# A change to a kernel

A Trainium2 kernel in raw Bass. Each change is traced through the code before it is run; then its result is given, and at the end why.

## The inputs

From the reference program:

~~~python
kernel_name = 'mk_xattn_ffn_d1_seqx_r4_ab06d1'
~~~

The reference program's inputs, by name, type and shape:

~~~text
x: float32 [4, 1024, 256]
ctx_1024: float32 [4, 64, 256]
mask_Bx1xSxS2_ik1: int32 [4, 1, 1024, 64]
L0_xattn_Wq: float32 [256, 256]
L0_xattn_bq: float32 [256]
L0_xattn_Wk: float32 [256, 16]
L0_xattn_bk: float32 [16]
L0_xattn_Wv: float32 [256, 16]
L0_xattn_bv: float32 [16]
L0_xattn_Wo: float32 [256, 256]
L0_xattn_bo: float32 [256]
L0_ffn_mix_kernel: float32 [3, 256]
L0_ffn_W1: float32 [9, 256, 64]
L0_ffn_b1: float32 [9, 64]
L0_ffn_W2: float32 [9, 64, 256]
L0_ffn_b2: float32 [9, 256]
L0_ffn_Wo1: float32 [256, 64]
L0_ffn_bo1: float32 [64]
L0_ffn_Wo2: float32 [64, 9]
L0_ffn_bo2: float32 [9]
L0_ffn_gamma: float32 [256]
L0_ffn_beta: float32 [256]
~~~

## The kernel

This version passes the check below. Parts that the changes do not touch are left out, as marked.

~~~python
from contextlib import ExitStack
import numpy as np
import concourse.bass as bass
from concourse import mybir
F32 = mybir.dt.float32
F32R = mybir.dt.float32r
BF16 = mybir.dt.bfloat16
I32 = mybir.dt.int32
ALU = mybir.AluOpType
ACT = mybir.ActivationFunctionType
AX = mybir.AxisListType
P = 128
B, S, D = 4, 1024, 256
SK = 64
H, DK = 16, 16
NPATH, DM = 9, 64
CH = 512
NJ = S // CH
NT = CH // P
KD = D // P
NPAIR = H // 2
NM = 5
EPS = 1e-5
MASKED = -float(2.0 ** 100)
C_ID = 0
C_IB = C_ID + P
C_D4 = C_IB + P // 2
C_D2 = C_D4 + 4 * SK
C_MI = C_D2 + 2 * SK
C_SM = C_MI + CH // 2
C_E = C_SM + 2 * P // 2
C_BC = C_E + NPAIR * 32
C_VM = C_BC + KD * NT * P
C_IO = C_VM + 32
C_N = C_IO + NPATH
def as_bf16(ones, word=0x3F80):
    return np.where(ones, word, 0).astype(np.uint16).view(np.float32)
def max_column(h):
    return h % 8 // 4 * 8 + h // 8 * 4 + h % 4
# ... lines 40 to 60 left out
def layer_program(nc, x, ctx, mask, Wq, bq, Wk, bk, Wv, bv, Wo, bo, mixk, W1, b1, W2, b2,
                  Wo1, bo1, Wo2, bo2, gamma, beta, consts, out):
    with ExitStack() as stack:
        def sb(name, shape, dt=F32):
            return stack.enter_context(nc.sbuf_tensor(name, shape, dt))
        def sem(name):
            return stack.enter_context(nc.semaphore(name))
# ... lines 68 to 92 left out
        def ln_buffers(n):
            return (sb(f"st{n}", [P, NT, 2, 3]), sb(f"su{n}", [P, NT, 3]), sb(f"dm{n}", [P, NT]), sb(f"mu{n}", [P, NT]),
                    sb(f"va{n}", [P, NT]), sb(f"vb{n}", [P, NT]), sb(f"ve{n}", [P, NT]), sb(f"rs{n}", [P, NT]))
# ... lines 96 to 137 left out
        ps = stack.enter_context(nc.psum_tensor("ps", [P, 8, CH], F32))
# ... lines 139 to 142 left out
        def bf16_bank(bank):
            return ps[:, bank, 0:CH // 2].bitcast(BF16)
# ... lines 145 to 162 left out
        s_xTp, s_xTh, s_xTl = sem("xT_in_psum"), sem("xT_hi"), sem("xT_lo")
        s_qp, s_q, s_qr = sem("q_in_psum"), sem("q_copied"), sem("q_rounded")
        s_sn, s_mx = sem("scores_for_max"), sem("max_taken")
        s_nmh, s_nm = sem("negmax_hi"), sem("negmax_split")
        s_nTp, s_nT = sem("negmaxT_in_psum"), sem("negmaxT_copied")
        s_st, s_e = sem("scoresT_in_psum"), sem("exp_done")
        s_o, s_dn, s_osb = sem("pv_in_psum"), sem("denominators_in_psum"), sem("pv_copied")
        s_rd, s_bc, s_oT = sem("denominators_inverted"), sem("inverse_spread"), sem("attn_normalised")
        s_wo, s_x1 = sem("wo_in_psum"), sem("x1_done")
        s_x2p, s_x2T = sem("x2T_in_psum"), sem("x2T_copied")
        s_early1, s_early2, s_early, s_earlyh = sem("early_one_term"), sem("early_two_terms"), sem("early_mixed"), sem("early_hi")
# ... lines 174 to 184 left out
        def at(b, per_row, n):
            return b * per_row + n
# ... lines 187 to 189 left out
        def quarter(g):
            return slice(32 * g, 32 * g + 32)
        def half_rows(a):
            return slice(64 * a, 64 * a + 64)
        def banks_for_max(n, f):
            return (6, 2) if n and not f else (2, 4)
        def row_broadcast(vec, n, parts=P):
            return vec.rearrange("(o n) -> o n", o=1).broadcast_to([parts, n])
        NFA, NFV, NU = NM, NM + 3, 2 * NM + 3
        class Path:
            def __init__(self, filled, read_by_act, read_by_dve, hi_done, lo_done):
                self.s_f, self.s_fa, self.s_fv, self.s_hh, self.s_hl = filled, read_by_act, read_by_dve, hi_done, lo_done
            def filled(self, b, j, use):
                return self.count(b, j, NU, self.uses.index(use) + 1)
            def read_by_act(self, b, j, n):
                return self.count(b, j, NFA, n)
            def read_by_dve(self, b, j, n):
                return self.first + self.count(b, j, NFV, n)
        class Usual(Path):
# ... lines 209 to 212 left out
            def count(self, b, j, per, n):
                return at(b, NJ * per, j * per + n)
            def bank(self, j, use):
                return 6 + (j * NU + self.uses.index(use)) % 2
            def h(self, m, rows=slice(0, P)):
                return hs[rows, m, :]
            def selected(self, m, r):
                return hs[0:r, m, :] if m < 4 else h4s[0:r, :]
            def hi(self, m, r):
                return hmh[0:r, m, :]
            def lo(self, m, r):
                return hml[0:r, m, :]
            def x(self, k):
                return xh2f[:, k, :]
        class Last(Path):
# ... lines 228 to 232 left out
            def count(self, b, j, per, n):
                return n
            def bank(self, j, use):
                return self.banks[use]
            def h(self, m, rows=slice(0, P)):
                return e[rows, m, :]
            def selected(self, m, r):
                return e[0:r, m, :] if m < 4 else e[0:r, 5, :]
            def hi(self, m, r):
                return lhh[0:r, m, :] if m < 4 else xTh[0:r, 0, :]
            def lo(self, m, r):
                return qr[0:r, m, :] if m < KD else lhl[0:r, m - KD, :] if m < 4 else xTl[0:r, 0, :]
            def x(self, k):
                return xh2[:, 1, k, :]
        usual, last = Usual(s_f, s_fa, s_fv, s_hh, s_hl), Last(s_lf, s_lfa, s_lfv, s_lhh, s_lhl)
        last_y = xin[:, 1]
        def rows_of(m):
            return P if m < 4 else DM + NPATH
        block = stack.enter_context(nc.Block())
        @block.sync
        def _(sp):
            def load(dst, src, s):
                sp.dma_start(dst, src).then_inc(s, 16)
# ... lines 256 to 265 left out
            def store(b, j):
                sp.wait_ge(s_yo, 1 + at(b, NJ, j + 1))
                sp.dma_start(outr[:, b, j], y[:, :, :]).then_inc(s_out[j], 16)
# ... lines 269 to 307 left out
        def _(pe):
            def two_pass(out_, lhs, rhs):
                for i in range(2):
                    for k in range(KD):
                        nc.tensor.matmul(out_, lhs[i](k), rhs(k), start=(i == 0 and k == 0), stop=False)
            def third_pass(out_, lhs, rhs):
                for k in range(KD):
                    mm = nc.tensor.matmul(out_, lhs(k), rhs(k), start=False, stop=(k == KD - 1))
                return mm
            def context_transposed():
                pe.wait_ge(s_ident, 16)
                pe.wait_ge(s_ctx, 16)
                for b in range(B):
                    for k in range(KD):
                        i = (k * B + b) * SK
                        mm = nc.tensor.transpose(ps[:, 3, i:i + SK], ctx_in[:, b, k * P:(k + 1) * P], ident[0:SK, 0:SK])
                mm.then_inc(s_setup_pe, 1)
# ... lines 325 to 331 left out
            def values():
                for b in range(B):
                    for k in range(KD):
                        mm = nc.tensor.matmul(ps[:, 1, b * DK:(b + 1) * DK], ctxT[:, k, b, :, :], wv[:, k, :],
                                              start=(k == 0), stop=(k == KD - 1))
                mm.then_inc(s_setup_pe, 1)
            def t1(b, j, bank, mask_bank=2):
                pe.wait_ge(s_mb, at(b, NJ, j + 1))
                if mask_bank == 2:
                    pe.wait_ge(s_mx, at(b, NJ * NT, j * NT))
                else:
                    pe.wait_ge(s_setup_v, 4)
                for k in range(NT):
                    mm = nc.tensor.transpose(bf16_bank(mask_bank)[:, k * P:(k + 1) * P], mb[:, k, :, :], ident_b)
                mm.then_inc(s_mTp, 1)
                pe.wait_ge(s_ln1, at(b, NJ, j + 1))
                if mask_bank == 2:
                    pe.wait_ge(s_nT, at(b, NJ, j))
                pe.wait_ge(s_q, at(b, NJ * KD, j * KD))
                pe.wait_ge(s_qr, at(b, NJ, j))
                for c in range(KD):
                    if bank == 0:
                        pe.wait_ge(s_x2T, at(b, NJ * KD, (j - 2) * KD + c + 1))
                    for k in range(NT):
                        mm = nc.tensor.transpose(ps[:, bank + c, k * P:(k + 1) * P], xh1[:, k, c * P:(c + 1) * P], ident)
                    mm.then_inc(s_xTp, 1)
            def wq(b, j, bank):
                pe.wait_ge(s_xTl, at(b, NJ, j + 1))
                if bank == 0:
                    pe.wait_ge(s_x2T, at(b, NJ * KD, (j - 1) * KD))
                for m in range(KD):
                    ms = slice(m * P, (m + 1) * P)
                    two_pass(ps[:, bank + m, :], (lambda k: wqh[:, k, ms], lambda k: wql[:, k, ms]), lambda k: xTh[:, k, :])
                    third_pass(ps[:, bank + m, :], lambda k: wqh[:, k, ms], lambda k: xTl[:, k, :]).then_inc(s_qp, 1)
            def scores_for_max(b, j, k, banks):
                if k == 0:
                    pe.wait_ge(s_qr, at(b, NJ, j + 1))
                    pe.wait_ge(s_km, at(b, 3, 1))
                    pe.wait_ge(s_mT, at(b, NJ, j + 1))
                if banks[k % 2] == 2 and k < 2:
                    pe.wait_ge(s_rd, at(b, NJ, j))
                if banks[k % 2] == 4 and k < 2:
                    pe.wait_ge(s_oT, at(b, NJ, j))
                if banks[k % 2] == 6 and k < 2:
                    pe.wait_ge(s_q, at(b, NJ * KD, (j + 1) * KD))
                if k >= 2:
                    pe.wait_ge(s_mx, at(b, NJ * NT, j * NT + k - 1))
                ks = slice(k * P, (k + 1) * P)
                bank = banks[k % 2]
                for a in range(2):
                    r = half_rows(a)
                    nc.tensor.matmul(ps[:, bank + a, :], mT[r, j, ks], mask_ident[r, :], start=True, stop=False)
                for m in range(KD):
                    for a in range(2):
                        r = half_rows(a)
                        mm = nc.tensor.matmul(ps[:, bank + a, m * 256:(m + 1) * 256], qr[r, m, ks], kmx[r, :],
                                              start=False, stop=(m == KD - 1))
                mm.then_inc(s_sn, 1)
            def negmax_transposed(b, j, bank, n):
                pe.wait_ge(s_nm, at(b, NJ, j + 1))
                if n:
                    pe.wait_ge(s_q, at(b, NJ * KD, (j + 1) * KD))
                if bank == 0 and n:
                    pe.wait_ge(s_x1, at(b, 2 * NJ, 2 * j))
                for k in range(NT):
                    mm = nc.tensor.transpose(bf16_bank(bank)[:, k * P:(k + 1) * P], nm[:, k, :, :], ident_b)
                mm.then_inc(s_nTp, 1)
            def scores_transposed(b, j, t, front):
                if t == 0:
                    if front:
                        pe.wait_ge(s_mT, at(b, NJ, j + 2))
                    pe.wait_ge(s_q, at(b, NJ * KD, (j + 1) * KD))
                    pe.wait_ge(s_km, at(b, 3, 2))
                    pe.wait_ge(s_mx, at(b, NJ * NT, (j + 1) * NT))
                for g in range(4):
                    if t and g % 2 == 0:
                        pe.wait_ge(s_e, at(b, NJ * 4, j * 4 + g // 2 + 1))
                    nc.tensor.matmul(ps[:, 2 + g, :], kst[quarter(g), :], q[quarter(g), t, :], start=True, stop=False)
                for g in (0, 2, 1, 3):
                    r = half_rows(g // 2)
                    nc.tensor.matmul(ps[:, 2 + g, :], mask_ident[r, 0:P], mT[r, j, :], start=False, stop=False)
                if t == 0:
                    pe.wait_ge(s_nT, at(b, NJ, j + 1))
                for g in range(4):
                    nc.tensor.matmul(ps[:, 2 + g, :], max_rows[quarter(g), t * P:(t + 1) * P], nmT[quarter(g), :],
                                     start=False, stop=True).then_inc(s_st, 1)
            def pv(b, j, front, f):
                pe.wait_ge(s_km, at(b, 3, 3))
                if front and f:
                    pe.wait_ge(s_q, at(b, NJ * KD, (j + 2) * KD))
                    pe.wait_ge(s_qr, at(b, NJ, j + 2))
                else:
                    pe.wait_ge(s_x2T, at(b, NJ * KD, j * KD))
                for half in range(2):
                    pe.wait_ge(s_e, at(b, NJ * 4, j * 4 + 2 * half + 2))
                    for p in range(4):
                        mm = nc.tensor.matmul(ps[32 * p:32 * p + 32, half, :], vd[:, :], e[:, 4 * half + p, :],
                                              start=True, stop=True)
                mm.then_inc(s_o, 1)
                for p in range(NPAIR):
                    for k in range(NT):
                        mm = nc.tensor.matmul(ps[32 * k:32 * k + 32, 2, 0:P], cst[:, C_E + 32 * p:C_E + 32 * p + 32],
                                              e[:, p, k * P:(k + 1) * P], start=(p == 0), stop=(p == NPAIR - 1))
                mm.then_inc(s_dn, 1)
            def spread(b, j):
                pe.wait_ge(s_rd, at(b, NJ, j + 1))
                for c in range(KD):
                    for k in range(NT):
                        w = C_BC + (c * NT + k) * P
                        mm = nc.tensor.matmul(ps[:, 4 + c, k * P:(k + 1) * P], cst[:, w:w + P], rD[:, :],
                                              start=True, stop=True)
                mm.then_inc(s_bc, 1)
            def project_out(b, j, tiles):
                if tiles[0] == 0:
                    pe.wait_ge(s_osb, at(b, NJ, j + 1))
                    pe.wait_ge(s_oT, at(b, NJ, j + 1))
                for k in tiles:
                    for c in range(KD):
                        mm = nc.tensor.matmul(ps[:, k // 2, (k % 2) * D:(k % 2 + 1) * D], osb[:, c, k * P:(k + 1) * P],
                                              wo[:, c, :], start=(c == 0), stop=(c == KD - 1))
                mm.then_inc(s_wo, 1)
            def t2(b, j, front):
                if front:
                    pe.wait_ge(s_nT, at(b, NJ, j + 2))
                pe.wait_ge(s_ln2, at(b, NJ, j + 1))
                for c in range(KD):
                    for k in range(NT):
                        mm = nc.tensor.transpose(ps[:, c, k * P:(k + 1) * P], xh2[:, j, k, c * P:(c + 1) * P], ident)
                    mm.then_inc(s_x2p, 1)
            def take_slot(b, j, use, L):
                if L is last:
                    if use == "h4":
                        pe.wait_ge(s_x2T, at(b, NJ * KD, NJ * KD))
                        pe.wait_ge(s_oT, at(b, NJ, NJ))
                    elif use[:3] == "rep":
                        pe.wait_ge(L.s_fa, min(int(use[3]) + 2, NFA))
                    elif use == "w2a":
                        pe.wait_ge(L.s_fv, 1)
                    elif use == "w2b":
                        pe.wait_ge(L.s_fv, 2)
                else:
                    before = j * NU + L.uses.index(use) - 2
                    if before < 0:
                        pe.wait_ge(L.s_fv, L.read_by_dve(b, 0, 0))
                    else:
                        act = L.by_act[before % NU]
                        reads = sum(L.by_act[i % NU] == act for i in range(before + 1))
                        if act:
                            pe.wait_ge(L.s_fa, at(b, NJ * NFA, reads))
                        else:
                            pe.wait_ge(L.s_fv, L.first + at(b, NJ * NFV, reads))
                return ps[:, L.bank(j, use), :]
            def w1(b, j, m, L=usual):
                o = take_slot(b, j, f"h{m}", L)
                js, ms = slice(j * CH, (j + 1) * CH), slice(m * P, (m + 1) * P)
                pe.wait_ge(s_xmh, at(b, NJ * KD, (j + 1) * KD))
                two_pass(o, (lambda k: w1h[:, k, ms], lambda k: w1l[:, k, ms]), lambda k: xmh[:, k, js])
                pe.wait_ge(s_xml, at(b, NJ * KD, (j + 1) * KD))
                third_pass(o, lambda k: w1h[:, k, ms], lambda k: xml[:, k, js]).then_inc(L.s_f, 1)
            def gate(b, j, L=usual):
                o = take_slot(b, j, "gate", L)
                pe.wait_ge(L.s_fa, L.read_by_act(b, j, L.tanh))
                for k in range(NT):
                    mm = nc.tensor.matmul(o[:, k * NPATH:(k + 1) * NPATH], thT[DM:, k * P:(k + 1) * P],
                                          wo2[DM:, :], start=True, stop=True)
                mm.then_inc(L.s_f, 1)
            def rep(b, j, m, L=usual):
# ... lines 499 to 501 left out
                for k in range(NT):
                    ks = slice(k * P, (k + 1) * P)
                    for a in range(2):
                        p = 2 * m + a
                        if p < NPATH:
                            sel = oh[:, k, p:p + 1].broadcast_to([P, DM])
                            mm = nc.tensor.matmul(o[a * DM:(a + 1) * DM, ks], sel, ident_b, start=True, stop=True)
                        else:
                            mm = nc.tensor.matmul(o[DM:DM + NPATH, ks], oh[:, k, 0:NPATH], ident_b,
                                                  start=True, stop=True)
                mm.then_inc(L.s_f, 1)
            def w2_product(b, j, k, terms, L=usual):
                if k % 2 == 0 and terms == "hi":
                    take_slot(b, j, ("w2a", "w2b")[k // 2], L)
                o = ps[:, L.bank(j, ("w2a", "w2b")[k // 2]), (k % 2) * D:(k % 2 + 1) * D]
                ks = slice(k * P, (k + 1) * P)
                for m in range(NM):
                    r = rows_of(m)
                    if terms == "hi":
                        if k == 0:
                            pe.wait_ge(L.s_hh, L.count(b, j, NM, m + 1))
                        nc.tensor.matmul(o, L.hi(m, r)[:, ks], w2h[0:r, m, :], start=(m == 0), stop=False)
                        nc.tensor.matmul(o, L.hi(m, r)[:, ks], w2l[0:r, m, :], start=False, stop=False)
                    else:
                        if k == 0:
                            pe.wait_ge(L.s_hl, L.first + L.count(b, j, NM, m + 1))
                        mm = nc.tensor.matmul(o, L.lo(m, r)[:, ks], w2h[0:r, m, :], start=False, stop=(m == NM - 1))
                if k % 2 == 1 and terms == "lo":
                    mm.then_inc(L.s_f, 1)
            def w2_tiles(b, j, tiles, L=usual):
                for k in tiles:
                    w2_product(b, j, k, "hi", L)
                    w2_product(b, j, k, "lo", L)
            def step(n, front, f, after, late=None):
                banks = banks_for_max(n, f)
                fb = 0 if f else 6
                if n:
                    scores_transposed(*n, 0, front)
                if f:
                    w1(*f, 0)
                    w1(*f, 4)
                    scores_transposed(*n, 1, front)
                if front:
                    wq(*front, fb)
                if n and not f:
                    scores_transposed(*n, 1, front)
                if late:
                    t2(*late, front)
                if not n:
                    values()
                if f:
                    w1(*f, 1)
                    gate(*f)
                if n:
                    pv(*n, front, f)
                if f:
                    w1(*f, 2)
                    w1(*f, 3)
                    rep(*f, 0)
                elif front:
                    scores_for_max(*front, 0, banks)
                    scores_for_max(*front, 1, banks)
                if not n:
                    t1(*after, 6, 1)
                if n:
                    spread(*n)
                if f:
                    rep(*f, 1)
                    if front:
                        scores_for_max(*front, 0, banks)
                    rep(*f, 2)
                    if front:
                        scores_for_max(*front, 1, banks)
                elif front:
                    scores_for_max(*front, 2, banks)
                    scores_for_max(*front, 3, banks)
                if n:
                    project_out(*n, (0, 1))
                if f:
                    rep(*f, 3)
                    if front:
                        scores_for_max(*front, 2, banks)
                    rep(*f, 4)
                if n:
                    project_out(*n, (2, 3))
                if f and front:
                    scores_for_max(*front, 3, banks)
                if f:
                    w2_tiles(*f, (0, 1))
                if front:
                    negmax_transposed(*front, fb if n else 0, n)
                if f:
                    w2_tiles(*f, (2, 3))
                if after and n and not f:
                    t1(*after, 6)
                if n and (f or n[1] == NJ - 1):
                    t2(*n, front)
                if after and f:
                    t1(*after, 0)
            context_transposed()
            keys()
            t1(0, 0, 6)
            pe.wait_ge(s_wqh, 1)
            pe.wait_ge(s_wql, 1)
            pe.wait_ge(s_rows, 16)
            step(None, (0, 0), None, (0, 1))
            pe.wait_ge(s_cst, 16)
            pe.wait_ge(s_wo_in, 32)
            step((0, 0), (0, 1), None, (1, 0))
            step((0, 1), (1, 0), None, (1, 1), (0, 0))
            for done in (s_w1h, s_w1l, s_w2h, s_w2l):
                pe.wait_ge(done, 1)
            with pe.Fori(1, B - 1) as r:
                step((r, 0), (r, 1), (r - 1, 0), (r + 1, 0))
                step((r, 1), (r + 1, 0), (r - 1, 1), (r + 1, 1))
            step((B - 1, 0), (B - 1, 1), (B - 2, 0), None)
            step((B - 1, 1), None, (B - 2, 1), None)
            f0, f1 = (B - 1, 0), (B - 1, 1)
            w1(*f0, 0)
            w1(*f0, 4)
            w1(*f0, 1)
            gate(*f0)
            w1(*f0, 2)
            w1(*f0, 3)
            rep(*f0, 0)
            rep(*f0, 1)
            w1(*f1, 4, last)
            rep(*f0, 2)
            w1(*f1, 0, last)
            rep(*f0, 3)
            w1(*f1, 1, last)
            rep(*f0, 4)
            gate(*f1, last)
            w1(*f1, 2, last)
            w1(*f1, 3, last)
            for m in range(NM):
                rep(*f1, m, last)
            w2_tiles(*f0, range(NT))
            w2_tiles(*f1, range(NT), last)
        @block.scalar
        def _(act):
            def load(dst, src, s):
                act.dma_start(dst, src).then_inc(s, 16)
# ... lines 645 to 651 left out
            def wq_high():
                act.wait_ge(s_wq, 32)
                nc.scalar.activation(wqh[:, :, :], wq32, ACT.Copy).then_inc(s_wqh, 1)
            def split_ffn_weights():
                act.wait_ge(s_wf, 16 * WF_LOADS)
                nc.scalar.activation(w1h[:, :, :], w1_32, ACT.Copy).then_inc(s_w1h, 1)
                nc.scalar.activation(w2h[:, 0:4, :], w2_32[:, 0:4, :], ACT.Copy)
                r = DM + NPATH
                nc.scalar.activation(w2h[0:r, 4, :], w2_32[0:r, 4, :], ACT.Copy).then_inc(s_w2h, 1)
            def copies_t1(b, j, bank, first=False, mask_bank=2):
                act.wait_ge(s_mTp, at(b, NJ, j + 1))
                if not first:
                    act.wait_ge(s_st, at(b, NJ * NPAIR, (j - 1) * NPAIR))
                nc.scalar.activation(mT[:, j, :], bf16_bank(mask_bank), ACT.Copy).then_inc(s_mT, 1)
                act.wait_ge(s_qp, at(b, NJ * KD, j * KD))
                for c in range(KD):
                    act.wait_ge(s_xTp, at(b, NJ * KD, j * KD + c + 1))
                    nc.scalar.activation(xTh[:, c, :], ps[:, bank + c, :], ACT.Copy).then_inc(s_xTh, 1)
            def q_copy(b, j, bank):
                act.wait_ge(s_st, at(b, NJ * NPAIR, j * NPAIR))
                for m in range(KD):
                    act.wait_ge(s_qp, at(b, NJ * KD, j * KD + m + 1))
                    nc.scalar.activation(q[:, m, :], ps[:, bank + m, :], ACT.Identity, bias=bqs[:, m:m + 1]).then_inc(s_q, 1)
            def maxima(b, j, bank):
                act.wait_ge(s_nTp, at(b, NJ, j + 1))
                act.wait_ge(s_st, at(b, NJ * NPAIR, j * NPAIR))
                nc.scalar.activation(nmT[:, :], bf16_bank(bank), ACT.Copy).then_inc(s_nT, 1)
            def softmax_exp(b, j, half):
                act.wait_ge(s_dn, at(b, NJ, j))
                for i in (2 * half, 2 * half + 1):
                    act.wait_ge(s_st, at(b, NJ * NPAIR, j * NPAIR + 2 * i + 2))
                    bank = 2 + 2 * (i % 2)
                    nc.scalar.activation(e[:, 2 * i:2 * i + 2, :], ps[:, bank:bank + 2, :], ACT.Exp).then_inc(s_e, 1)
            def pv_copy(b, j):
                act.wait_ge(s_o, at(b, NJ, j + 1))
                act.wait_ge(s_wo, at(b, 2 * NJ, 2 * j))
                nc.scalar.activation(osb[:, :, :], ps[:, 0:2, :], ACT.Copy).then_inc(s_osb, 1)
            def copy_t2(b, j):
                act.wait_ge(s_xm, at(b, NJ * KD, 0))
                for c in range(KD):
                    act.wait_ge(s_x2p, at(b, NJ * KD, j * KD + c + 1))
                    nc.scalar.activation(x2T[:, c, 1 + j * CH:1 + (j + 1) * CH], ps[:, c, :], ACT.Copy).then_inc(s_x2T, 1)
            def layernorm1_apply(b, j):
# ... lines 695 to 699 left out
                a.then_inc(s_ln1, 1)
            def layernorm2_apply(b, j):
                act.wait_ge(s_ln2b, at(b, NJ, j + 1))
                for k in range(NT):
                    a = nc.scalar.activation(xh2[:, j, k, :], x1[:, j, k, :], ACT.Identity,
                                             bias=ln2[5][:, k:k + 1], scale=ln2[7][:, k:k + 1])
                a.then_inc(s_ln2, 1)
            def mixed_hi(b, j):
                for c in range(KD):
                    act.wait_ge(s_xm, at(b, NJ * KD, j * KD + c + 1))
                    nc.scalar.activation(xmh[:, c, j * CH:(j + 1) * CH], xm[:, c, :], ACT.Copy).then_inc(s_xmh, 1)
            def early_mixed_hi(b):
                for c in range(KD):
                    act.wait_ge(s_early, at(b, KD, c + 1))
                    nc.scalar.activation(xmh[:, c, 0:CH - 1], xm[:, c, 0:CH - 1], ACT.Copy).then_inc(s_earlyh, 1)
            def hidden(b, j, m, L=usual):
                act.wait_ge(L.s_f, L.filled(b, j, f"h{m}"))
                bank = L.bank(j, f"h{m}")
                if L is usual and m == 0:
                    act.wait_ge(s_hl, 1 + at(b, NJ * NM, j * NM))
                if m == 4:
                    if L is last:
                        act.wait_ge(s_dn, at(b, NJ, NJ))
                        act.wait_ge(s_f, usual.filled(b, 0, "gate"))
                    nc.scalar.activation(L.h(4, slice(0, DM)), ps[0:DM, bank, :], ACT.Identity, bias=b1s[0:DM, 4:5])
                    nc.scalar.activation(thT[DM:, :], ps[DM:, bank, :], ACT.Tanh, bias=b1s[DM:, 4:5]).then_inc(L.s_fa, 1)
                else:
                    nc.scalar.activation(L.h(m), ps[:, bank, :], ACT.Identity, bias=b1s[:, m:m + 1]).then_inc(L.s_fa, 1)
            def keep_xh2(b, j):
                act.wait_ge(s_yg, 1 + at(b, NJ, j))
                nc.scalar.activation(xh2f[:, :, :], xh2[:, j], ACT.Copy).then_inc(s_xh2f, 1)
            def selected_hi(b, j, m, L=usual):
                act.wait_ge(L.s_fv, L.read_by_dve(b, j, m + 2))
                r = rows_of(m)
                nc.scalar.activation(L.hi(m, r), L.selected(m, r), ACT.Copy).then_inc(L.s_hh, 1)
            def step(n, front, f, after, late=None):
                if n:
                    softmax_exp(*n, 0)
                if f:
                    hidden(*f, 0)
                    hidden(*f, 4)
                if n:
                    softmax_exp(*n, 1)
                if late:
                    layernorm2_apply(*late)
                if front:
                    q_copy(*front, 0 if f else 6)
                if late:
                    copy_t2(*late)
                if f:
                    hidden(*f, 1)
                if f and f[1] == 0:
                    mixed_hi(f[0], 1)
                if f and n[1] == NJ - 1:
                    early_mixed_hi(n[0])
                if after and f:
                    layernorm1_apply(*after)
                if n:
                    pv_copy(*n)
                if f:
                    hidden(*f, 2)
                    hidden(*f, 3)
                    keep_xh2(*f)
                    for m in range(NM):
                        selected_hi(*f, m)
                if after and not f:
                    layernorm1_apply(*after)
                if n and n[1] == 0 and not f:
                    split_ffn_weights()
                if not n:
                    copies_t1(*after, 6, False, 1)
                if front:
                    maxima(*front, 0 if f or not n else 6)
                if after and n and not f:
                    copies_t1(*after, 6)
                if n and (f or n[1] == NJ - 1):
                    layernorm2_apply(*n)
                    copy_t2(*n)
                if n and n[1] == NJ - 1 and not f:
                    early_mixed_hi(n[0])
                if after and f:
                    copies_t1(*after, 0)
            act.wait_ge(s_init, 1)
            nc.scalar.activation(tables[:, :], halfneg[:, :], ACT.Exp)
            layernorm1_apply(0, 0)
            wq_high()
            copies_t1(0, 0, 6, True)
            step(None, (0, 0), None, (0, 1))
            step((0, 0), (0, 1), None, (1, 0))
            step((0, 1), (1, 0), None, (1, 1), (0, 0))
            act.wait_ge(s_w1l, 1)
            act.wait_ge(s_w2l, 1)
            act.wait_ge(s_ones, 1)
            with act.Fori(1, B - 1) as r:
                step((r, 0), (r, 1), (r - 1, 0), (r + 1, 0))
                step((r, 1), (r + 1, 0), (r - 1, 1), (r + 1, 1))
            step((B - 1, 0), (B - 1, 1), (B - 2, 0), None)
            step((B - 1, 1), None, (B - 2, 1), None)
            f0, f1 = (B - 1, 0), (B - 1, 1)
            hidden(*f0, 0)
            hidden(*f0, 4)
            hidden(*f0, 1)
            mixed_hi(*f1)
            hidden(*f0, 2)
            hidden(*f0, 3)
            keep_xh2(*f0)
            selected_hi(*f0, 0)
            hidden(*f1, 4, last)
            selected_hi(*f0, 1)
            hidden(*f1, 0, last)
            selected_hi(*f0, 2)
            hidden(*f1, 1, last)
            selected_hi(*f0, 3)
# ... lines 813 to 818 left out
        def _(dve):
            v = nc.vector
            def memsets():
                v.memset(x2T[:, :, 0:1], 0.0).then_inc(s_fv, 1)
                v.memset(x2T[:, :, S + 1:S + 2], 0.0)
                v.memset(oh[:, :, :], 0.0)
            def transposed_context_copied():
                dve.wait_ge(s_setup_pe, 1)
                for a in range(2):
                    ins = v.tensor_copy(ctxT[:, :, :, a, :], ps[:, 3, :].rearrange("p (c b s) -> p c b s", c=KD, b=B))
                ins.then_inc(s_setup_v, 1)
            def key_weights_repeated():
                dve.wait_ge(s_wk, 16 * WK_LOADS)
                v.tensor_copy(wk8[:, :, :].rearrange("p c (h d) -> p c h d", h=8),
                              wk[:, :, :].rearrange("p c (h d) -> p c h d", h=1).broadcast_to([P, KD, 8, DK])).then_inc(s_setup_v, 1)
            def keys():
                dve.wait_ge(s_setup_pe, 2)
                v.tensor_scalar(krep[:, :, :], ps[:, 4, 0:B * SK].rearrange("p (b s) -> p b s", b=B), bks[:, 0:1],
                                float(DK) ** -0.5, ALU.add, ALU.mult).then_inc(s_setup_v, 1)
            def values():
                dve.wait_ge(s_setup_pe, 3)
                v.tensor_tensor(vall[:, :, :], ps[:, 1, 0:B * DK].rearrange("p (b d) -> p b d", b=B),
                                bvs[:, :].rearrange("p (b d) -> p b d", b=1).broadcast_to([P, B, DK]),
                                ALU.add).then_inc(s_setup_v, 1)
            def wq_lo():
                dve.wait_ge(s_wqh, 1)
                v.tensor_tensor(wql[:, :, :], wq32, wqh[:, :, :].bitcast(F32), ALU.subtract).then_inc(s_wql, 1)
# ... lines 846 to 870 left out
            def row_stats(src, ln, tiles):
                for k in tiles:
                    a = v.bn_stats(ln[0][:, k].rearrange("p a c -> p (a c)"), src(k))
                return a
# ... lines 875 to 887 left out
            def stats(src, ln, sems, count, sign=1.0):
                row_stats(src, ln, range(NT)).then_inc(sems[0], 1)
                variance(ln, sems, count, count, sign)
            def normalise(dst, src, ln, s_r, s_done, count):
                dve.wait_ge(s_r, count)
                for k in range(NT):
                    a = v.tensor_scalar(dst(k), src(k), ln[3][:, k:k + 1], ln[7][:, k:k + 1], ALU.subtract, ALU.mult)
                a.then_inc(s_done, 1)
# ... lines 896 to 909 left out
            def q_round(b, j):
                for m in range(KD):
                    dve.wait_ge(s_q, at(b, NJ * KD, j * KD + m + 1))
                    a = v.tensor_copy(qr[:, m, :], q[:, m, :])
                a.then_inc(s_qr, 1)
            def take_max(b, j, k, banks):
                dve.wait_ge(s_sn, at(b, NJ * NT, j * NT + k + 1))
                bank = banks[k % 2]
                v.tensor_reduce(mx[:, k, :].rearrange("p (a h) -> p a h", a=2),
                                ps[:, bank:bank + 2, :].rearrange("p a (h s) -> p a h s", s=SK),
                                AX.X, ALU.max).then_inc(s_mx, 1)
            def split_max(b, j):
                dve.wait_ge(s_mx, at(b, NJ * NT, (j + 1) * NT))
                maxima = mx[:, :, :].rearrange("p k (r h) -> p k r h", r=1).broadcast_to([P, NT, 4, H])
                v.tensor_copy(nm[:, :, :, 0:H], maxima).then_inc(s_nmh, 1)
                dve.wait_ge(s_nmh, at(b, NJ, j + 1))
                v.tensor_tensor(nm[:, :, :, H:2 * H], maxima, nm[:, :, :, 0:H], ALU.subtract).then_inc(s_nm, 1)
            def invert(b, j):
                dve.wait_ge(s_dn, at(b, NJ, j + 1))
                v.reciprocal(rD[:, :], ps[:, 2, 0:P]).then_inc(s_rd, 1)
            def attn_normalise(b, j):
                dve.wait_ge(s_bc, at(b, NJ, j + 1))
                dve.wait_ge(s_osb, at(b, NJ, j + 1))
                v.tensor_tensor(osb[:, :, :], osb[:, :, :], ps[:, 4:6, :], ALU.mult).then_inc(s_oT, 1)
            def x1_stats(b, j, half):
                c = at(b, NJ, j + 1)
                h = slice(2 * half, 2 * half + 2)
                dve.wait_ge(s_xb, c)
                dve.wait_ge(s_wo, at(b, 2 * NJ, 2 * j + half + 1))
                v.tensor_tensor(x1[:, j, h, :], ps[:, half, :].rearrange("p (k d) -> p k d", d=D), x1[:, j, h, :],
                                ALU.add).then_inc(s_x1, 1)
                dve.wait_ge(s_x1, at(b, 2 * NJ, 2 * j + half + 1))
                row_stats(lambda k: x1[:, j, k, :], ln2, (2 * half, 2 * half + 1)).then_inc(s_ln2s, 1)
                if half:
                    variance(ln2, (s_ln2s, s_ln2h, s_ln2p, s_ln2v), c, 2 * c, -1.0)
            def mix(b, j, last, sems):
                dve.wait_ge(s_x2T, at(b, NJ * KD, (j + 1) * KD))
                for c in range(KD):
                    n = at(b, KD, c + 1)
                    t, m = j * CH, slice(0, last)
                    if j == 0:
                        dve.wait_ge(s_xml, at(b, NJ * KD, 0))
                    else:
                        dve.wait_ge(s_xml, at(b, NJ * KD, (j - 1) * KD + c + 1))
                        dve.wait_ge(s_xmh, at(b, NJ * KD, (j - 1) * KD + c + 1))
# ... lines 955 to 961 left out
            def second_mix(b):
                mix(b, 1, CH, (s_mix1, s_mix2, s_xm))
            def early_mix(b):
                mix(b, 0, CH - 1, (s_early1, s_early2, s_early))
# ... lines 966 to 977 left out
            def mixed_lo(b, j):
                for c in range(KD):
                    dve.wait_ge(s_xmh, at(b, NJ * KD, j * KD + c + 1))
                    js = slice(j * CH, (j + 1) * CH)
                    v.tensor_tensor(xml[:, c, js], xm[:, c, :], xmh[:, c, js].bitcast(F32), ALU.subtract).then_inc(s_xml, 1)
# ... lines 983 to 993 left out
                def per_tile(t):
                    return t[:, :].rearrange("p (k n) -> p k n", n=1).broadcast_to([P, NT, NPATH])
# ... lines 996 to 1008 left out
            def selected_lo(b, j, m, L=usual):
                dve.wait_ge(L.s_hh, L.count(b, j, NM, m + 1))
                r = rows_of(m)
                v.tensor_tensor(L.lo(m, r), L.selected(m, r), L.hi(m, r).bitcast(F32), ALU.subtract).then_inc(L.s_hl, 1)
            def residual(b, j, half, L=usual):
                c = at(b, NJ, j + 1)
                if half == 0 and L is usual:
                    dve.wait_ge(s_xh2f, c)
                use = ("w2a", "w2b")[half]
                dve.wait_ge(L.s_f, L.filled(b, j, use))
                k = 2 * half
                x = xh2f[:, k:k + 2, :] if L is usual else xh2[:, 1, k:k + 2, :]
                v.tensor_tensor(x, x, ps[:, L.bank(j, use), :].rearrange("p (k d) -> p k d", d=D), ALU.add).then_inc(L.s_fv, 1)
            def residual_stats(b, j, half, L=usual):
                c, k = at(b, NJ, j + 1), 2 * half
                dve.wait_ge(L.s_fv, L.read_by_dve(b, j, NFV - 1 + half))
                row_stats(L.x, ln3, (k, k + 1)).then_inc(s_ln3s, 1)
                if half:
                    variance(ln3, (s_ln3s, s_ln3h, s_ln3p, s_ln3v), c, 2 * c)
            def layernorm3_apply(b, j):
                c = at(b, NJ, j + 1)
                normalise(lambda k: xh2f[:, k, :], lambda k: xh2f[:, k, :], ln3, s_ln3r, s_ln3, c)
            def step(n, front, f, after):
                banks = banks_for_max(n, f)
                if after and not f:
                    layernorm1_stats(*after)
                if after and f:
                    layernorm1_stats(*after)
                if f and f[1] == 0:
                    second_mix(f[0])
                if f and n[1] == NJ - 1:
                    early_mix(n[0])
                if front:
                    q_round(*front)
                if not n:
                    values()
                if f:
                    argmax(*f)
                if n:
                    invert(*n)
                if f:
                    select(*f, 0)
                elif front:
                    take_max(*front, 0, banks)
                    take_max(*front, 1, banks)
                if n:
                    attn_normalise(*n)
                if f:
                    select(*f, 1)
                    select(*f, 2)
                    if front:
                        take_max(*front, 0, banks)
                        take_max(*front, 1, banks)
                    select(*f, 3)
                    select(*f, 4)
                    if front:
                        take_max(*front, 2, banks)
                    if n:
                        x1_stats(*n, 0)
                    if front:
                        take_max(*front, 3, banks)
                        split_max(*front)
                else:
                    if front:
                        take_max(*front, 2, banks)
                        take_max(*front, 3, banks)
                        split_max(*front)
                    if n:
                        x1_stats(*n, 0)
                if n:
                    x1_stats(*n, 1)
                if f:
                    residual(*f, 0)
                    residual_stats(*f, 0)
                    residual(*f, 1)
                if f:
                    residual_stats(*f, 1)
                if f and n[1] == NJ - 1:
                    last_column(n[0])
                if n and not front:
                    second_mix(n[0])
                if after:
                    x_lo(*after, 0 if f else 6)
                if f:
                    layernorm3_apply(*f)
                elif n and n[1] == NJ - 1:
                    dve.wait_ge(s_wf, 16 * WF_LOADS)
                    early_mix(n[0])
                    last_column(n[0])
            transposed_context_copied()
            layernorm1_stats(0, 0)
            memsets()
            key_weights_repeated()
            keys()
            wq_lo()
            x_lo(0, 0, 6)
            step(None, (0, 0), None, (0, 1))
            step((0, 0), (0, 1), None, (1, 0))
            ffn_weights_lo()
            step((0, 1), (1, 0), None, (1, 1))
            with dve.Fori(1, B - 1) as r:
                step((r, 0), (r, 1), (r - 1, 0), (r + 1, 0))
                step((r, 1), (r + 1, 0), (r - 1, 1), (r + 1, 1))
            step((B - 1, 0), (B - 1, 1), (B - 2, 0), None)
            step((B - 1, 1), None, (B - 2, 1), None)
            f0, f1 = (B - 1, 0), (B - 1, 1)
            v.memset(e[DM:, 4, :], 1.0).then_inc(s_lones, 1)
# ... lines 1116 to 1149 left out
        def _(pool):
# ... lines 1151 to 1162 left out
            def value_operand(b):
                pool.wait_ge(s_setup_v, 4)
                pool.wait_ge(s_cst, 16)
                pool.wait_ge(s_dn, at(b, NJ, 0))
                g.tensor_tensor(vd[:, :].rearrange("p (h d) -> p h d", h=2), vall[:, bass.ds(b, 1), :].broadcast_to([P, 2, DK]),
                                cst[:, C_VM:C_VM + 32].rearrange("p (h d) -> p h d", h=2), ALU.mult).then_inc(s_km, 1)
            def rstd(ln, s_v, s_r, c):
                pool.wait_ge(s_v, c)
                g.tensor_tensor(ln[7][:, :], ln[6][:, :], halfneg[:, :], ALU.pow).then_inc(s_r, 1)
            def rstd1(b, j):
                c = at(b, NJ, j + 1)
                rstd(ln1, s_ln1v, s_ln1r, c)
                pool.wait_ge(s_ln1r, c)
                g.tensor_tensor(ln1[5][:, :], ln1[3][:, :], ln1[7][:, :], ALU.mult).then_inc(s_ln1b, 1)
            def rstd2(b, j):
                c = at(b, NJ, j + 1)
                rstd(ln2, s_ln2v, s_ln2r, c)
                pool.wait_ge(s_ln2r, c)
                g.tensor_tensor(ln2[5][:, :], ln2[3][:, :], ln2[7][:, :], ALU.mult).then_inc(s_ln2b, 1)
            def add_bo(b, j, f):
                if f:
                    pool.wait_ge(s_x1b, at(f[0], NJ, f[1] + 1))
                pool.wait_ge(s_x[j], at(b, 16, 16))
                for k in range(NT):
                    a = g.tensor_tensor(x1[:, j, k], xin[:, j, k], bos[:, :], ALU.add)
                a.then_inc(s_xb, 1)
            def add_beta(b, j):
                pool.wait_ge(s_yo, at(b, NJ, j))
                for k in range(NT):
                    a = g.tensor_tensor(x1b[:, j, k], x1[:, j, k], bts[:, :], ALU.add)
                a.then_inc(s_x1b, 1)
            def mixed_lo(b, j):
                for c in range(KD):
                    pool.wait_ge(s_xmh, at(b, NJ * KD, j * KD + c + 1))
                    js = slice(j * CH, (j + 1) * CH)
                    g.tensor_tensor(xml[:, c, js], xm[:, c, :], xmh[:, c, js].bitcast(F32), ALU.subtract).then_inc(s_xml, 1)
            def early_mixed_lo(b):
                for c in range(KD):
                    pool.wait_ge(s_earlyh, at(b, KD, c + 1))
                    js = slice(0, CH - 1)
                    g.tensor_tensor(xml[:, c, js], xm[:, c, js], xmh[:, c, js].bitcast(F32), ALU.subtract).then_inc(s_earlyl, 1)
            def finish(b, j):
                c = at(b, NJ, j + 1)
                pool.wait_ge(s_ln3, c)
                pool.wait_ge(s_out[1 - j], at(b, 16, 16))
                for k in range(NT):
                    a = g.tensor_tensor(y[:, k], xh2f[:, k], gms[:, :], ALU.mult)
                a.then_inc(s_yg, 1)
                pool.wait_ge(s_yg, 1 + c)
                pool.wait_ge(s_x1b, c)
                for k in range(NT):
                    a = g.tensor_tensor(y[:, k], y[:, k], x1b[:, j, k], ALU.add)
                a.then_inc(s_yo, 1)
            def selected_lo(b, j, m):
                pool.wait_ge(s_hh, usual.count(b, j, NM, m + 1))
                r = rows_of(m)
                g.tensor_tensor(usual.lo(m, r), usual.selected(m, r), usual.hi(m, r).bitcast(F32), ALU.subtract).then_inc(s_hl, 1)
            def step(n, front, f, after, next_f):
                if front and front[1] == 0:
                    operands(front[0])
                if after:
                    rstd1(*after)
                if f and f[1] == 0:
                    mixed_lo(f[0], 1)
                if f and n[1] == NJ - 1:
                    early_mixed_lo(n[0])
                if front and front[1] == 0:
                    value_operand(front[0])
                if f:
                    for m in range(NM):
                        selected_lo(*f, m)
                if next_f:
                    add_beta(*next_f)
                if n:
                    rstd2(*n)
                if front:
                    if not next_f:
                        pool.wait_ge(s_wo_in, 32)
                    add_bo(*front, next_f)
                if f:
                    rstd(ln3, s_ln3v, s_ln3r, at(f[0], NJ, f[1] + 1))
                if f:
                    finish(*f)
                elif n and n[1] == NJ - 1:
                    early_mixed_lo(n[0])
            pool.wait_ge(s_init, 1)
            rstd1(0, 0)
            pool.wait_ge(s_setup_v, 3)
            pool.wait_ge(s_rows, 16)
            step(None, (0, 0), None, (0, 1), None)
            step((0, 0), (0, 1), None, (1, 0), None)
            pool.wait_ge(s_wf, 16 * WF_LOADS)
            step((0, 1), (1, 0), None, (1, 1), (0, 0))
            with pool.Fori(1, B - 1) as r:
                step((r, 0), (r, 1), (r - 1, 0), (r + 1, 0), (r - 1, 1))
                step((r, 1), (r + 1, 0), (r - 1, 1), (r + 1, 1), (r, 0))
            step((B - 1, 0), (B - 1, 1), (B - 2, 0), None, (B - 2, 1))
            step((B - 1, 1), None, (B - 2, 1), None, (B - 1, 0))
            f0, f1 = (B - 1, 0), (B - 1, 1)
            for k in range(NT):
                a = g.tensor_tensor(x1[:, 1, k], x1[:, 1, k], bts[:, :], ALU.add)
            a.then_inc(s_lx1b, 1)
            rstd(ln3, s_ln3v, s_ln3r, at(B - 1, NJ, 1))
            finish(*f0)
            rstd(ln3, s_ln3v, s_ln3r, at(B - 1, NJ, 2))
WK_LOADS = 4
WF_LOADS = KD + 1 + 4 + 3 + 4
_PREFIX = ("L0_xattn_", "L0_ffn_")
_ATTN = ["Wq", "bq", "Wk", "bk", "Wv", "bv", "Wo", "bo"]
_FFN = ["mix_kernel", "W1", "b1", "W2", "b2", "Wo1", "bo1", "Wo2", "bo2", "gamma", "beta"]
def kernel(**inputs):
    from concourse import bacc
    from concourse.bass_utils import run_bass_kernel_spmd
    nc = bacc.Bacc("TRN2", target_bir_lowering=False, num_devices=1)
    names = ["x", "ctx_1024", "mask_Bx1xSxS2_ik1"] + [_PREFIX[0] + n for n in _ATTN] + [_PREFIX[1] + n for n in _FFN]
    arrays = {n: np.ascontiguousarray(inputs[n]) for n in names}
    arrays["constants"] = constants()
    args = [nc.dram_tensor(f"in_{n}", a.shape, mybir.dt.from_np(a.dtype), kind="ExternalInput").ap()
            for n, a in arrays.items()]
    out = nc.dram_tensor("out_0", (B, S, D), F32, kind="ExternalOutput").ap()
# ... lines 1283 to 1286 left out
~~~

## The check

Each version is built for the chip and then run in the instruction-level simulator with its race detector on. The run must end, and the outputs must be finite and agree with the reference within bounds. A version can fail by a data race, a semaphore race, a deadlock, NaN or inf, wrong values, a read of memory that it has not written, or a refusal by the build. The simulator fills memory that was never written with NaN and refuses most reads of bytes that still belong to an earlier tile.

## Change 1, to the kernel above

~~~diff
--- before.py
+++ after.py
@@ -391,8 +391,6 @@
                 pe.wait_ge(s_nm, at(b, NJ, j + 1))
                 if n:
                     pe.wait_ge(s_q, at(b, NJ * KD, (j + 1) * KD))
-                if bank == 0 and n:
-                    pe.wait_ge(s_x1, at(b, 2 * NJ, 2 * j))
                 for k in range(NT):
                     mm = nc.tensor.transpose(bf16_bank(bank)[:, k * P:(k + 1) * P], nm[:, k, :, :], ident_b)
                 mm.then_inc(s_nTp, 1)
@@ -400,6 +398,8 @@
                 if t == 0:
                     if front:
                         pe.wait_ge(s_mT, at(b, NJ, j + 2))
+                    else:
+                        pe.wait_ge(s_nT, at(b, NJ, j + 1))
                     pe.wait_ge(s_q, at(b, NJ * KD, (j + 1) * KD))
                     pe.wait_ge(s_km, at(b, 3, 2))
                     pe.wait_ge(s_mx, at(b, NJ * NT, (j + 1) * NT))
@@ -419,7 +419,6 @@
                 pe.wait_ge(s_km, at(b, 3, 3))
                 if front and f:
                     pe.wait_ge(s_q, at(b, NJ * KD, (j + 2) * KD))
-                    pe.wait_ge(s_qr, at(b, NJ, j + 2))
                 else:
                     pe.wait_ge(s_x2T, at(b, NJ * KD, j * KD))
                 for half in range(2):
@@ -450,8 +449,9 @@
                         mm = nc.tensor.matmul(ps[:, k // 2, (k % 2) * D:(k % 2 + 1) * D], osb[:, c, k * P:(k + 1) * P],
                                               wo[:, c, :], start=(c == 0), stop=(c == KD - 1))
                 mm.then_inc(s_wo, 1)
-            def t2(b, j, front):
-                if front:
+            def t2(b, j, front, late):
+                pe.wait_ge(s_x1, at(b, 2 * NJ, 2 * (j + 1)))
+                if late:
                     pe.wait_ge(s_nT, at(b, NJ, j + 2))
                 pe.wait_ge(s_ln2, at(b, NJ, j + 1))
                 for c in range(KD):
@@ -543,10 +543,10 @@
                     scores_transposed(*n, 1, front)
                 if front:
                     wq(*front, fb)
+                if late:
+                    t2(*late, front, True)
                 if n and not f:
                     scores_transposed(*n, 1, front)
-                if late:
-                    t2(*late, front)
                 if not n:
                     values()
                 if f:
@@ -588,14 +588,13 @@
                     scores_for_max(*front, 3, banks)
                 if f:
                     w2_tiles(*f, (0, 1))
+                    w2_tiles(*f, (2, 3))
                 if front:
-                    negmax_transposed(*front, fb if n else 0, n)
-                if f:
-                    w2_tiles(*f, (2, 3))
+                    negmax_transposed(*front, 3 if f else 6 if n else 0, n)
                 if after and n and not f:
                     t1(*after, 6)
                 if n and (f or n[1] == NJ - 1):
-                    t2(*n, front)
+                    t2(*n, front, False)
                 if after and f:
                     t1(*after, 0)
             context_transposed()
@@ -738,14 +737,13 @@
                 if f:
                     hidden(*f, 0)
                     hidden(*f, 4)
+                if late:
+                    layernorm2_apply(*late)
+                    copy_t2(*late)
                 if n:
                     softmax_exp(*n, 1)
-                if late:
-                    layernorm2_apply(*late)
                 if front:
                     q_copy(*front, 0 if f else 6)
-                if late:
-                    copy_t2(*late)
                 if f:
                     hidden(*f, 1)
                 if f and f[1] == 0:
@@ -768,12 +766,13 @@
                     split_ffn_weights()
                 if not n:
                     copies_t1(*after, 6, False, 1)
+                if n and (f or n[1] == NJ - 1):
+                    layernorm2_apply(*n)
                 if front:
-                    maxima(*front, 0 if f or not n else 6)
+                    maxima(*front, 3 if f else 6 if n else 0)
                 if after and n and not f:
                     copies_t1(*after, 6)
                 if n and (f or n[1] == NJ - 1):
-                    layernorm2_apply(*n)
                     copy_t2(*n)
                 if n and n[1] == NJ - 1 and not f:
                     early_mixed_hi(n[0])
@@ -1065,6 +1064,7 @@
                         take_max(*front, 2, banks)
                     if n:
                         x1_stats(*n, 0)
+                        x1_stats(*n, 1)
                     if front:
                         take_max(*front, 3, banks)
                         split_max(*front)
@@ -1075,8 +1075,7 @@
                         split_max(*front)
                     if n:
                         x1_stats(*n, 0)
-                if n:
-                    x1_stats(*n, 1)
+                        x1_stats(*n, 1)
                 if f:
                     residual(*f, 0)
                     residual_stats(*f, 0)
@@ -1228,17 +1227,17 @@
                     early_mixed_lo(n[0])
                 if front and front[1] == 0:
                     value_operand(front[0])
+                if next_f:
+                    add_beta(*next_f)
                 if f:
                     for m in range(NM):
                         selected_lo(*f, m)
-                if next_f:
-                    add_beta(*next_f)
-                if n:
-                    rstd2(*n)
                 if front:
                     if not next_f:
                         pool.wait_ge(s_wo_in, 32)
                     add_bo(*front, next_f)
+                if n:
+                    rstd2(*n)
                 if f:
                     rstd(ln3, s_ln3v, s_ln3r, at(f[0], NJ, f[1] + 1))
                 if f:
~~~

### Trace

1. The hunks in order.
 - `negmax_transposed`: drops `wait_ge(s_x1, 2j)`, tied to bank 0 with `n`.
 - `scores_transposed`, t == 0: without `front`, adds a wait on `s_nT` j+1 ahead of the writes to banks 2–5.
 - `pv`: drops the wait `s_qr` j+2 (banks 0, 1, 2).
 - `t2`: new `late` argument. It adds `s_x1` ≥ 2(j+1), and the `s_nT` wait applies only when late (banks 0, 1).
 - PE step: late `t2` moves ahead of `scores_transposed(*n, 1)`. `w2_tiles (2, 3)` moves ahead of `negmax_transposed`, whose bank becomes 3 with f, 6 with n only, 0 otherwise.
 - ACT step: late `layernorm2_apply` and `copy_t2` move ahead of `softmax_exp(*n, 1)`. The normal `layernorm2_apply(*n)` moves ahead of `maxima`, which gets the same bank expression.
 - DVE step: `x1_stats(*n, 1)` follows `x1_stats(*n, 0)` directly, ahead of `take_max 3` in f steps.
 - Pool step: `add_beta` goes ahead of `selected_lo`, and `rstd2(*n)` goes behind `add_bo`.

2. Do the bank expressions agree on PE and ACT? Step 1 (n None) gives 0 on both. Steps (0,0) and (0,1) have no f and give 6. All later steps with a front have f and give 3. The two agree. Operands stay a bf16 transpose into PSUM and an ACT read of PSUM, as before.

3. Is bank 3 free when negmax writes it in an f step? `banks_for_max` gives (2, 4), so k = 0 and 2 use banks 2, 3 and k = 1 and 3 use 4, 5. Negmax waits `s_nm` ≥ j+1, and `split_max` first waits `s_mx` (j+1)*NT, so every `take_max` read is complete. `softmax_exp` read bank 3 earlier, and `pv` waited for `s_e`. No accumulation group is open there.

4. Who next writes bank 3 after `maxima` reads it? It is `scores_transposed` t = 0, g = 1 in the next step, and its matmul comes before the inner `s_nT` wait. With a front, the branch's explicit wait is `s_mT` j+2. And the previous step's PE ran `t1(*after, 0)` with `mask_bank == 2`, which does `pe.wait_ge(s_nT, at(b, NJ, j))` for `after`. Middle trip n=(1,0), front=(1,1), after=(2,0): that wait is 4, and maxima(1,1) is the fourth increment. PE has therefore already waited for the read. For n=(3,1) there was no `after`, and the added else branch waits `s_nT` ≥ 8, the last increment. Both cases are ordered by a direct semaphore. In between, `t2` writes banks 0, 1 and `t1` writes 2, 0, 1, never 3.

5. Banks 0 and 1 lost the `s_x1` wait in negmax and the `s_nT` wait in normal `t2`. Normal `t2` overwrites the `project_out` results that `x1_stats` reads. The new wait is 2(j+1): for n=(1,0) it is 6, the second increment of that tile; for n=(3,1) it is 16 (at(3,4,4)). Here `at(b, 2*NJ, ...)` has NJ=2, so each row adds 4, and n=(1,0) gives 4+2=6. Increments total 2 per tile over 8 tiles, which is 16. The wait is reachable and exact. Negmax no longer uses bank 0 beside n, so `s_nT` protects nothing there. Step 1 still uses bank 0, whose next writer is late `t2` or `pv(0,0)`. `pv(0,0)` comes first, after `scores_transposed` waited `s_nT` ≥ 1.

6. `pv` without `s_qr`: does any DVE read of banks 0, 1 rely on it? `q_round` reads q in SBUF. The PSUM reader of `wq`'s output is `q_copy`, and `s_q` ≥ (j+2)*KD remains. `x_lo` read bank 0 before `wq`, which waits `s_xTl`. The previous tile's `x1_stats` is covered by `t2`. `scores_for_max` k == 0 waits `s_qr` itself before it reads qr. The overwrite of q by the next `q_copy` follows PE matmuls issued after that wait (`s_st`). The wait was spare.

7. Does the late block deadlock? Step n=(0,1), front=(1,0). PE runs scores t=0, `wq(1,0)` into 6, 7, `t2(0,0)`, scores t=1. ACT runs exp half 0, `layernorm2_apply(0,0)`, `copy_t2(0,0)`, exp half 1, `q_copy`. `t2` waits `s_x1` ≥ 2 (previous step), `s_nT` ≥ 2 (maxima(0,1), previous step) and `s_ln2` ≥ 1, which ACT gives after `s_ln2b` from Pool's previous step. `copy_t2` waits `s_xm` ≥ 0 and `s_x2p`. Scores t=1 needs `s_e` ≥ 4+1 and 4+2, both from half 0. `wq` needs only the already made xTl. There is no cycle. `pv(0,1)` then waits `s_x2T` ≥ 2, already given.

8. Does `w2_tiles (2, 3)` before negmax block? Use w2b has index 12 of 13; its slot wait is on index 10, a rep read by `select(4)`. DVE does that before `take_max 2`. `s_hh` and `s_hl` come from `selected_hi` and `selected_lo`, neither of which needs `maxima`. `residual` comes later on DVE and is not needed here.

9. Moved DVE `x1_stats(n, 1)` before `take_max 3`: it waits for the second `s_wo`, given by `project_out (2, 3)`, which PE issues before `scores_for_max 3`. That one needs `s_mx` for k=1, already taken. Without f, both halves sit in the else branch, after `split_max`, with `project_out` already issued. The body of `variance` is left out; the argument list is unchanged and Pool's printed lines increment none of its intermediate semaphores.

10. ACT `layernorm2_apply(*n)` ahead of `maxima`: it waits `s_ln2b`, from Pool `rstd2`, behind `selected_lo` (fed by ACT's earlier `selected_hi`) and `add_bo` (`s_x1b`, `s_x`). `s_ln2v` comes from DVE `x1_stats`, which needs `s_wo` from before negmax on PE. None needs maxima(front). PE's negmax needs `s_nm`, which DVE reaches independently. The chain ends.

11. Pool: `add_bo(front)` overwrites `x1[:, j]`, which `layernorm2_apply` of the tile two back reads on ACT. Formerly `rstd2(*n)` stood ahead and ordered this through PE. Is that order lost?
 - Step n=(0,1), front=(1,0): the reader is late `layernorm2_apply(0,0)` of the same step. There is no `selected_lo`. But `value_operand(1)` runs before `add_bo` and waits `s_dn` ≥ at(1, 2, 0) = 2. The second `s_dn` increment is in `pv(0,1)`, issued by PE after late `t2` waited `s_ln2` ≥ 1. The read is done.
 - Step n=(1,0), front=(1,1), f=(0,0): the reader is `layernorm2_apply(0,1)` in the step before. `selected_lo` waits `s_hh` from this step's `selected_hi`, which follows DVE select, which follows PE `rep`, which follows `t2(0,1)`'s wait on `s_ln2` ≥ 2. Ordered. The same holds for n=(3,0).
 - Step n=(0,0), front=(0,1): x1[1] has no earlier reader.

12. `add_beta` earlier: it reads x1 of `next_f`, written by DVE. Pool's `rstd2` of that tile in the previous step waited `s_ln2v`, after that write. Its `s_yo` wait for (0,1) is ≥ 1, which the `1 +` in `store` shows is met before any finish; for (r-1,1) it is 2r-1, given by 2r-2 finishes plus one. It neither races nor stalls. `add_bo`'s `s_x1b` wait stays behind it.

13. `rstd2` behind `add_bo`: the x tile of front was already needed for its own layernorm 1, so `s_x[j]` is not new. `next_inputs` is left out; its conditions for reusing xin cannot be read. The order of `s_xb` increments is unchanged. After the last step, Pool's in-place x1[1] update still follows `finish`, which follows `layernorm3_apply`, which follows `second_mix(3)` waiting on `s_x2T` of the last tile.

14. Forecast: no fault was found. The riskiest new access is Pool's `add_bo(1,0)` write of x1[:, 0] against the late ACT read, closed by `pool.wait_ge(s_dn, at(b, NJ, 0))`. The second is negmax in bank 3, closed by `t1`'s `s_nT` wait and the new else branch. The version is expected to pass; the remaining doubt lies in the unseen bodies.

Verdict before the run: it passes the check (chance of passing: 88 in 100).

### Result

The version passed the check.

## Why change 1 passed

A near version failed with a data race:

~~~text
PsumBankConflict: PSUM bank conflict (core 0): Activation READ(ps) and the earlier PE WRITE(ps) both use PSUM bank 3, partitions 0-31, and nothing orders them: the earlier instruction is PE instruction #1727 and engine Activation is only synchronized with PE instructions through #1712.
Prior Instruction I-1753 :  PE Matmult out=[dt.float32@ps_set+1536:[[4096, 128], [1, 512]]] in=[dt.bfloat16@mT_set+512:[[1024, 64], [1, 512]], dt.bfloat16@cst_set+1152:[[4562, 64], [1, 128]]] start_tensor_calc=False stop_tensor_calc=False tile_size=(64, 128) tile_position=(0, 0) 
[cut]
~~~

From that version to this one:

~~~diff
--- before.py
+++ after.py
@@ -399,4 +399,6 @@
                     if front:
                         pe.wait_ge(s_mT, at(b, NJ, j + 2))
+                    else:
+                        pe.wait_ge(s_nT, at(b, NJ, j + 1))
                     pe.wait_ge(s_q, at(b, NJ * KD, (j + 1) * KD))
                     pe.wait_ge(s_km, at(b, 3, 2))
~~~

The weak spot is PSUM bank 3, where `negmax_transposed(*front, 3 if f else 6 if n else 0, n)` now writes and ACT `maxima` reads. The next writer is `scores_transposed` at t == 0, whose g = 1 key and mask matmuls come before its inner `s_nT` wait.

The call `t2(*n, front, False)` no longer waits on `s_nT`. Up to n = (3,0), the preceding step's `t1` supplies the order: its `pe.wait_ge(s_nT, at(b, NJ, j))` is 4 for after = (2,0) and 7 for after = (3,1). The step for n = (3,0) has no `after`, so for n = (3,1) only the new `else` wait, `s_nT` ≥ 8, holds PE back until the eighth and last `maxima` has read the bank.

The near version lacks exactly that wait. Its message names an ACT read and a PE mask matmul on bank 3 (`ps_set+1536`, `mT_set+512`, so j = 1). The count fits: 1712 is likely the last negmax transpose, then come 8 `t2` transposes, 4 key matmuls, and mask matmuls in the order g = 0, 2, 1, reaching 1727 at g = 1. The reader is likely `maxima(3,1)`.

The deciding rule is in the message: two engines' accesses to one bank and quadrant must be ordered. The Trainium skill's PSUM page states the same rule for the chip.

The trace in hindsight. The forecast was right. Step 4 decided it: it found both `t1`'s wait (4 for after = (2,0)) and the `else` wait (8), and noted that n = (3,1) had no preceding `after`. The near version's message confirms that case.

Step 14 ranked bank 3 second, behind `add_bo`.

Step 8's slot indices rest on the left-out use list. Step 6's remark on `x_lo`, step 9's on `variance`, and step 12's extra `s_yo` increment rest on left-out lines too. The pass settles, in the simulator, step 13's doubt about reusing `xin`; chip behaviour was not run.

To carry over. When a PSUM hand-over moves to another bank and a wait is dropped elsewhere, find the wait that orders the bank's next writer in every step, above all in the last steps, where an optional stage that carried the wait is absent.
